# A change to a kernel

A Trainium2 kernel in Tile for eight cores. Each change is traced through the code before it is run; then its result is given, and at the end why.

## The inputs

From the reference program:

~~~python
kernel_name = 'mk_macaron_d1_jaxref_r8_150ebf'
_drawn_inputs = setup_float32
def setup_float32(seed: int=0):
    np.random.seed(seed)
    _w = jnp.asarray
    def _L0_attn_setup():
        import jax, jax.numpy as jnp
        import numpy as np
        B, S, E = (2, 512, 128)
        H = 16
        W = 32
        def _chunk3(x):
            prev = jnp.pad(x[:, :-1], ((0, 0), (1, 0), (0, 0), (0, 0), (0, 0)))
            nxt = jnp.pad(x[:, 1:], ((0, 0), (0, 1), (0, 0), (0, 0), (0, 0)))
            return jnp.stack([prev, x, nxt], axis=-1)
        key = jax.random.key(0)
        ks = jax.random.split(key, 4)
        hs = jax.random.normal(ks[0], (B, S, E), jnp.float32)
        def lin(k):
            kw, kb = jax.random.split(k)
            return (jax.random.normal(kw, (E, E), jnp.float32) * 0.02, jax.random.normal(kb, (E,), jnp.float32) * 0.02)
        Wq, bq = lin(ks[1])
        Wk, bk = lin(ks[2])
        Wv, bv = lin(ks[3])
        return {'hidden_states': hs, 'Wq': Wq, 'bq': bq, 'Wk': Wk, 'bk': bk, 'Wv': Wv, 'bv': bv}
    _L0_attn_in = _L0_attn_setup()
    def _L0_ffn_setup():
        import jax, jax.numpy as jnp
        import numpy as np
        D_MODEL = 128
        N_EXPERTS = 8
        TOP_K = 2
        HIDDEN = 4 * D_MODEL
        key = jax.random.key(0)
        ks = jax.random.split(key, 6)
        B, S = (2, 256)
        x = jax.random.normal(ks[0], (B, S, D_MODEL), dtype=jnp.float32)
        shared_w1 = jax.random.normal(ks[1], (HIDDEN, D_MODEL), dtype=jnp.float32) * 0.02
        shared_w2 = jax.random.normal(ks[2], (D_MODEL, HIDDEN), dtype=jnp.float32) * 0.02
        experts_w1 = jax.random.normal(ks[3], (N_EXPERTS, HIDDEN, D_MODEL), dtype=jnp.float32) * 0.02
        experts_w2 = jax.random.normal(ks[4], (N_EXPERTS, D_MODEL, HIDDEN), dtype=jnp.float32) * 0.02
        gate_w = jax.random.normal(ks[5], (N_EXPERTS, D_MODEL), dtype=jnp.float32) * 0.02
        return {'x': x, 'shared_w1': shared_w1, 'shared_w2': shared_w2, 'experts_w1': experts_w1, 'experts_w2': experts_w2, 'gate_w': gate_w}
    _L0_ffn_in = _L0_ffn_setup()
    _d = {'L0_attn_hidden_states': _L0_attn_in['hidden_states'], 'L0_attn_Wq': _L0_attn_in['Wq'], 'L0_attn_bq': _L0_attn_in['bq'], 'L0_attn_Wk': _L0_attn_in['Wk'], 'L0_attn_bk': _L0_attn_in['bk'], 'L0_attn_Wv': _L0_attn_in['Wv'], 'L0_attn_bv': _L0_attn_in['bv'], 'L0_ffn_shared_w1': _L0_ffn_in['shared_w1'], 'L0_ffn_shared_w2': _L0_ffn_in['shared_w2'], 'L0_ffn_experts_w1': _L0_ffn_in['experts_w1'], 'L0_ffn_experts_w2': _L0_ffn_in['experts_w2'], 'L0_ffn_gate_w': _L0_ffn_in['gate_w']}
    _x0 = _d['L0_attn_hidden_states']
    _d['L0_attn_hidden_states'] = jax.random.normal(jax.random.fold_in(jax.random.key(0), 1), (2, 1024, 128), dtype=_x0.dtype)
    del _x0
    return _d
def setup_float32(seed=0):
    import zlib
    import numpy as np
    out = dict(_drawn_inputs(seed))
    spreads = {}
    factors = {'L0_attn_Wq': 8.0,
     'L0_attn_bq': 26.34,
     'L0_attn_Wk': 8.0,
     'L0_attn_bk': 64.0,
     'L0_attn_bv': 2.703}
    for name, (base, spread) in spreads.items():
        noise = np.random.default_rng([zlib.crc32(name.encode()), seed]).standard_normal(out[name].shape)
        drawn = base * np.exp(spread * noise) if base else spread * noise
        out[name] = jnp.asarray(drawn.astype(out[name].dtype))
    for name, factor in factors.items():
        out[name] = (out[name] * factor).astype(out[name].dtype)
    return out
def setup_inputs():
    return {k: jnp.asarray(v).astype(jnp.bfloat16) for k, v in setup_float32(0).items()}
~~~

## The kernel

This version passes the check below.

~~~python
import numpy as np
import ml_dtypes
from concourse import bass, mybir
BF = mybir.dt.bfloat16
F32 = mybir.dt.float32
ALU = mybir.AluOpType
ACTF = mybir.ActivationFunctionType
AX = mybir.AxisListType
ENG = mybir.EngineType
NEG = -1.0e30
EPS = 1e-5
SCALE = float(1.0 / np.sqrt(8.0))
CH = {"A": [2, 3, 4, 5], "B": [0, 1, 6, 7]}
def input_shard_spec():
    return {"L0_attn_hidden_states": ("core_a", ("core_b", "hbm"), None)}
def _tables():
    bf = ml_dtypes.bfloat16
    c = np.zeros((128, 768), np.float32)
    c[:, :128] = np.eye(128)
    for g in range(4):
        for k in range(4):
            c[32 * g + k, 128 + k * 96 : 128 + (k + 1) * 96] = 1.0
        for i in range(32):
            for h in range(4):
                c[32 * g + i, 512 + h * 32 + i] = 1.0
    for q in range(128):
        h = (q // 8) % 4
        c[q, 640 + 32 * h : 672 + 32 * h] = 1.0
    r = np.zeros((8, 128, 448), np.float32)
    for p in range(8):
        beg, end = p % 4 == 0, p % 4 == 3
        m = np.zeros((2, 32, 96), np.float32)
        for i in range(32):
            if beg:
                m[0, i, : 32 - i] = NEG
            if end:
                m[1, i, 95 - i :] = NEG
        for g in range(4):
            r[p, 32 * g : 32 * g + 32, :96] = m[0]
            r[p, 32 * g : 32 * g + 32, 96:192] = m[1]
        fl = np.ones(192, np.float32)
        if beg:
            fl[:32] = 0
        if end:
            fl[160:] = 0
        r[p, 0, 192:384] = fl - 1.0
        r[p, :, 384:416] = fl[0]
        r[p, :, 416:448] = fl[191]
    return c.astype(bf), r.astype(bf)
def kernel(tc, ins, outs):
    nc = tc.nc
    x = ins["L0_attn_hidden_states"][:, :, :].rearrange("b s d -> (b s) d")
    outr = outs[0][:, :, :].rearrange("b s d -> (b s) d").rearrange("(r q p t) d -> q p r (t d)", r=8, q=4, t=2)
    cnp, rnp = _tables()
    c_dram = nc.inline_tensor(cnp, name="c_tab")
    r_dram = nc.inline_tensor(rnp, name="r_tab")
    V, S, T, G = nc.vector, nc.scalar, nc.tensor, nc.gpsimd
    with (
        tc.sbuf_pool(name="const", bufs=1) as const,
        tc.sbuf_pool(name="work", bufs=3) as work,
        tc.psum_pool(name="psf", bufs=5) as psf,
        tc.psum_pool(name="psm", bufs=3) as psm,
        tc.manual_schedule(engines={ENG.PE, ENG.Activation, ENG.SP, ENG.DVE, ENG.Pool}),
    ):
        def bank(name, dt=F32, pool=None):
            pool = pool or psm
            return pool.tile([128, 512] if dt == F32 else [128, 1024], dt, name=name, tag="ps" + pool.name)
        def ct(shape, dt, name):
            return const.tile(shape, dt, name=name)
        xt = {k: ct([128, 128], BF, f"x{k}") for k in "BA"}
        nc.sync.dma_start(
            out=xt["B"][:], in_=x.rearrange("(q p) d -> q p d", q=4)[0:4:3, :, :]
        )
        nc.sync.dma_start(out=xt["A"][:], in_=x[64:192, :])
        sw = ct([128, 2, 512], BF, "sw")
        nc.scalar.dma_start(out=sw[:, 0, :], in_=ins["L0_ffn_shared_w1"][:, :].rearrange("(p j) d -> p (j d)", j=4))
        nc.scalar.dma_start(out=sw[:, 1, :], in_=ins["L0_ffn_shared_w2"][:, :])
        ident = ct([128, 128], BF, "ident")
        G.dma_start(out=ident[:], in_=c_dram[:, 0:128])
        gw = ct([8, 128], BF, "gw")
        G.dma_start(out=gw[:], in_=ins["L0_ffn_gate_w"][:, :])
        ew1, ew2 = ins["L0_ffn_experts_w1"], ins["L0_ffn_experts_w2"]
        swT = ct([128, 2, 512], BF, "swT")
        w1T = [[swT[:, 0, j * 128 : j * 128 + 128] for j in range(4)]]
        w2T = [[swT[:, 1, j * 128 : j * 128 + 128] for j in range(4)]]
        for a in range(0, 8, 2):
            t1 = ct([128, 1, 1024], BF, f"w1T{a}")
            t2 = ct([128, 4, 256], BF, f"w2T{a}")
            nc.sync.dma_start_transpose(out=t1[:], in_=ew1[a : a + 2, :, :].rearrange("e h d -> (e h) d"))
            nc.sync.dma_start_transpose(out=t2[:], in_=ew2[a : a + 2, :, :].rearrange("e d h -> (e d) h"))
            for i in range(2):
                w1T.append([t1[:, 0, i * 512 + j * 128 : i * 512 + j * 128 + 128] for j in range(4)])
                w2T.append([t2[:, j, i * 128 : i * 128 + 128] for j in range(4)])
        zero = ct([128, 512], BF, "zero")
        V.memset(zero[:], 0.0)
        mhalf = ct([128, 1], F32, "mhalf")
        G.memset(mhalf[:], -0.5)
        epst = ct([128, 1], F32, "epst")
        V.memset(epst[:], EPS)
        one = ct([1, 128], BF, "one")
        V.memset(one[:], 1.0)
        warm = ct([128, 1], F32, "warm")
        S.activation(warm[:], zero[:, 0:1], ACTF.Silu)
        def keep_busy(n, w=512):
            pw = bank("pw", pool=psf)
            for _ in range(n):
                T.matmul(pw[:, :w], lhsT=zero[:, :128], rhs=zero[:, :w], start=True, stop=True)
        keep_busy(6)
        class Ln:
            def __init__(self, xin):
                self.x = xin
                self.st = work.tile([128, 6], F32, name="st")
                self.mv = work.tile([128, 2], F32, name="mv")
                self.rs = work.tile([128, 1], F32, name="rs")
            def stats(self):
                V.bn_stats(self.st[:], self.x)
            def aggr(self):
                V.bn_aggr(self.mv[:], self.st[:])
            def rstd(self):
                V.tensor_scalar_add(self.rs[:], self.mv[:, 1:2], EPS)
                G.tensor_tensor(self.rs[:], self.rs[:], mhalf[:], ALU.pow)
            def std(self):
                S.activation(self.rs[:], self.mv[:, 1:2], ACTF.Sqrt, bias=epst[:])
            def recip(self):
                V.reciprocal(self.rs[:], self.rs[:])
            def norm(self):
                self.xn = work.tile([128, 128], BF, name="xn")
                V.tensor_scalar(self.xn[:], self.x, self.mv[:, 0:1], self.rs[:, 0:1], ALU.subtract, ALU.mult)
            def flip(self):
                pt = bank("pt", BF)
                T.transpose(pt[:, :128], self.xn[:], ident[:])
                return pt[:, :128]
        gwT = ct([128, 8], BF, "gwT")
        def gates(xs, name):
            R = []
            for k, xnT in xs:
                p = bank("plg")
                T.matmul(p[:, :8], lhsT=xnT, rhs=gwT[:], start=True, stop=True)
                l = work.tile([128, 8], F32, name="l")
                V.tensor_copy(l[:], p[:, :8])
                R.append([k, l])
            for r in R:
                v = work.tile([128, 8], F32, name="v")
                V.max(v[:], r[1][:])
                r.append(v)
            for r in R:
                d = work.tile([128, 1], F32, name="d")
                V.tensor_sub(d[:], r[2][:, 0:1], r[2][:, 1:2])
                r.append(d)
            return R, name
        def gates_tanh(st):
            for r in st[0]:
                th = work.tile([128, 1], F32, name="th")
                S.activation(th[:], r[3][:], ACTF.Tanh, scale=0.5)
                r[3] = th
        def gates_end(st):
            R, name = st
            for r in R:
                k, l, v, th = r
                h2 = work.tile([128, 1], F32, name="h2")
                V.tensor_scalar(h2[:], th[:], -0.25, 0.25, ALU.mult, ALU.add)
                a = work.tile([128, 8], F32, name="a")
                V.tensor_scalar(a[:], l[:], v[:, 0:1], th[:, 0:1], ALU.is_ge, ALU.mult)
                r += [h2, a]
            for k, l, v, th, h2, a in R:
                V.tensor_scalar(a[:], a[:], 0.5, h2[:, 0:1], ALU.mult, ALU.add)
            out = {}
            for k, l, v, th, h2, a in R:
                g = ct([128, 8], F32, f"{name}{k}")
                V.scalar_tensor_tensor(g[:], l[:], v[:, 1:2], a[:], ALU.is_ge, ALU.mult)
                out[k] = g
            return out
        class Ffn:
            def __init__(self, lead=2):
                self.q, self.lead = [], lead
            def push(self, e, xnT, acc_in, acc_out, g):
                hp = bank("hp", pool=psf)
                for j in range(4):
                    T.matmul(hp[:, j * 128 : (j + 1) * 128], lhsT=w1T[e][j], rhs=xnT, start=True, stop=True)
                s = work.tile([128, 512], BF, name="s", bufs=4)
                S.activation(s[:], hp[:], ACTF.Silu)
                self.q.append((e, s, acc_in, acc_out, g))
                if len(self.q) > self.lead:
                    self.pop()
            def pop(self):
                e, s, acc_in, acc_out, g = self.q.pop(0)
                eo = bank("eo", pool=psf)
                for j in range(4):
                    T.matmul(eo[:, :128], lhsT=s[:, j * 128 : (j + 1) * 128], rhs=w2T[e][j], start=j == 0, stop=j == 3)
                sc = 0.5 if e == 0 else g()[:, e - 1 : e]
                V.scalar_tensor_tensor(acc_out, eo[:, :128], sc, acc_in, ALU.mult, ALU.add)
        xnT = {k: ct([128, 128], BF, f"xnT{k}") for k in "BA"}
        acc1 = {k: ct([128, 128], F32, f"acc1{k}") for k in "BA"}
        lnB, lnA = Ln(xt["B"][:]), Ln(xt["A"][:])
        lnB.stats()
        lnB.aggr()
        lnB.rstd()
        lnA.stats()
        lnA.aggr()
        lnB.norm()
        lnA.rstd()
        def prep_shared(m):
            p = bank("psw", BF, pool=psf)
            for j in range(4):
                src = sw[:, 0, j * 128 : (j + 1) * 128] if m == 0 else sw[:, 1, :].rearrange("p (a j) -> p j a", j=4)[:, j, :]
                T.transpose(p[:, j * 128 : (j + 1) * 128], src, ident[:])
            S.copy(swT[:, m, :], p[:, :512])
        prep_shared(0)
        ptB = lnB.flip()
        V.tensor_copy(xnT["B"][:], ptB)
        prep_shared(1)
        wn = ct([128, 3, 128], BF, "wn")
        for i, n in enumerate("qkv"):
            G.dma_start(out=wn[:, i, :], in_=ins[f"L0_attn_W{n}"][:, :])
        brow = ct([1, 3, 128], BF, "brow")
        for i, n in enumerate("qkv"):
            G.dma_start(out=brow[:, i, :], in_=ins[f"L0_attn_b{n}"][:].rearrange("(o p) -> o p", o=1))
        pid = nc.gpsimd.partition_id()
        cst = ct([128, 768], BF, "cst")
        G.dma_start(out=cst[:, 128:768], in_=c_dram[:, 128:768])
        hot = cst[:, 512:640]
        hmask = cst[:, 640:768].rearrange("p (o h q) -> p o h q", o=1, h=4)
        rk = ct([128, 448], BF, "rk")
        G.dma_start(out=rk[:], in_=r_dram[bass.ds(pid, 1), :, :].rearrange("a p c -> (a p) c"))
        absent = rk[0:1, 192:384]
        vaug = {k: ct([96, 4, 16, 9], BF, f"vaug{k}") for k in "AB"}
        mx = {k: ct([128, 4, 32], BF, f"mx{k}") for k in "AB"}
        for k in "AB":
            G.memset(vaug[k][:], 1.0)
            G.memset(mx[k][:], 0.0)
        wT = ct([128, 3, 128], BF, "wT")
        bcv = ct([128, 130], F32, "bcv")
        bc, bvb = bcv[:, 0:2], bcv[:, 2:130]
        f1 = Ffn()
        gt = {}
        gst = None
        for e in range(9):
            for k in "BA":
                if e == 0 and k == "A":
                    lnA.norm()
                    ptA = lnA.flip()
                    V.tensor_copy(xnT["A"][:], ptA)
                    p = bank("pg", BF)
                    T.transpose(p[:, :8], gw[:], ident[:8, :8])
                    V.tensor_copy(gwT[:], p[:, :8])
                f1.push(e, xnT[k][:], xt[k][:] if e == 0 else acc1[k][:], acc1[k][:], (lambda k=k: gt[k]))
                if e == 0 and k == "A":
                    gst = gates([(q, xnT[q][:]) for q in "BA"], "g1")
                    gates_tanh(gst)
                if e == 1 and k == "A":
                    gt = gates_end(gst)
            if e == 3:
                p = bank("pwq", BF)
                for i in range(3):
                    T.transpose(p[:, i * 128 : (i + 1) * 128], wn[:, i, :], ident[:])
                V.tensor_copy(wT[:], p[:, :384].rearrange("p (i c) -> p i c", i=3))
        x2T = ct([128, 256], BF, "x2T")
        x2E = ct([128, 192], BF, "x2E")
        hb = ct([128, 2, 32], BF, "hb")
        ev = ct([128, 8, 64], BF, "ev")
        with tc.collective(replica_groups=[list(range(8))], shared_outs=[ev[:]], sems=1) as cc:
            (recv,) = cc.sems
            lnB, lnA = Ln(acc1["B"][:]), Ln(acc1["A"][:])
            f1.pop()
            lnB.stats()
            f1.pop()
            lnB.aggr()
            lnB.std()
            lnA.stats()
            lnA.aggr()
            lnA.std()
            S.activation(warm[:], zero[:, 0:1], ACTF.Exp)
            p = bank("pbc")
            for i in range(2):
                T.matmul(p[:, i : i + 1], lhsT=brow[:, i, :], rhs=one[:, 0:1], start=True, stop=True)
            T.matmul(p[:, 2:130], lhsT=one[:], rhs=brow[:, 2, :], start=True, stop=True)
            lnB.recip()
            lnA.recip()
            lnB.norm()
            lnA.norm()
            keep_busy(4)
            ptB = lnB.flip()
            V.tensor_copy(x2E[:, 32:160], ptB)
            ptA = lnA.flip()
            V.tensor_copy(x2T[:, 64:192], ptA)
            V.tensor_copy(hb[:], x2E[:, 32:160].rearrange("p (a t) -> p a t", a=4)[:, 0:4:3, :])
            S.copy(bcv[:], p[:, 0:130])
            pqA = bank("pq")
            T.matmul(pqA[:, :128], lhsT=brow[:, 0, :], rhs=one[:], start=True, stop=False)
            cc.remote_dma_broadcast_einops(
                ev[:], hb[:].rearrange("p a t -> p (a t)"), remote_sem=recv, repeat="R p f -> S p R f"
            )
            G.tensor_copy(x2T[:, 0:64], x2E[:, 32:96])
            G.tensor_copy(x2T[:, 192:256], x2E[:, 96:160])
            cc.wait_inc(recv, 16, acquire=[ev[:]])
        kT = ct([128, 256], BF, "kT")
        kE = ct([128, 192], BF, "kE")
        qbd = {k: ct([128, 4, 4, 32], BF, f"qbd{k}") for k in "AB"}
        qs = ct([128, 4, 1, 32], BF, "qs")
        def project_q(k):
            p = pqA if k == "A" else bank("pq")
            rhs = x2T[:, 64:192] if k == "A" else x2E[:, 32:160]
            T.matmul(p[:, :128], lhsT=wT[:, 0, :], rhs=rhs, start=k == "B", stop=True)
            q = p[:, :128].rearrange("p (c o q) -> p c o q", c=4, o=1)
            if k == "B":
                S.activation(qs[:], q, ACTF.Identity, bias=bcv[:, 0:1])
                q = qs[:]
            return q
        def mask_q(k, q):
            (V if k == "A" else G).tensor_tensor(
                qbd[k][:], q.to_broadcast([128, 4, 4, 32]), hmask.to_broadcast([128, 4, 4, 32]), ALU.mult
            )
        def win(c, t, tE):
            if c == 0:
                return tE[:, 0:96]
            if c == 7:
                return tE[:, 96:192]
            return t[:, 32 * (c - 1) : 32 * (c - 1) + 96]
        def project_v(k):
            p = bank("pv")
            for i, c in enumerate(CH[k]):
                edge = {0: 0, 7: 1}.get(c)
                o = p[:96, i * 128 : (i + 1) * 128]
                T.matmul(o, lhsT=win(c, x2T, x2E), rhs=wT[:, 2, :], start=k == "A" or i == 0, stop=k == "A")
                if edge is not None:
                    T.matmul(
                        o, lhsT=absent[:, edge * 96 : edge * 96 + 96], rhs=brow[:, 2, :], start=False, stop=i == 3
                    )
            S.copy(vaug[k][:, :, :, 0:8], p[:96, :].rearrange("p (c h d) -> p c h d", c=4, h=16))
        def q_rows(k, r, i):
            return qbd[k][r, i, :, :].rearrange("p h q -> p (h q)")
        def max_mm(k, g):
            r = slice(32 * g, 32 * g + 32)
            pa = bank("pa", pool=psf)
            for i, c in enumerate(CH[k]):
                edge = {0: 0, 7: 1}.get(c)
                o = pa[:, i * 96 : (i + 1) * 96]
                if edge is not None:
                    T.matmul(o, lhsT=hot[r, :], rhs=rk[r, edge * 96 : edge * 96 + 96], start=True, stop=False)
                T.matmul(o, lhsT=q_rows(k, r, i), rhs=win(c, kT, kE)[r, :], start=edge is None, stop=True)
            return pa
        def max_red(k, g, pa):
            V.tensor_reduce(mx[k][:, g, 0:4], pa[:, :384].rearrange("p (c k) -> p c k", c=4), AX.X, ALU.max)
        P = {k: [ct([96, 4, 128], BF, f"P{k}{g}") for g in range(4)] for k in "AB"}
        nm = {k: [ct([128, 128], BF, f"nm{k}{u}") for u in range(2)] for k in "AB"}
        def score_mm(k, g):
            r = slice(32 * g, 32 * g + 32)
            pb = bank("pb", pool=psf)
            for i, c in enumerate(CH[k]):
                edge = {0: 0, 7: 1}.get(c)
                o = pb[:96, i * 128 : (i + 1) * 128]
                T.matmul(o, lhsT=win(c, kT, kE)[r, :], rhs=q_rows(k, r, i), start=i == 0, stop=False)
                if edge is not None:
                    T.matmul(o, lhsT=rk[r, edge * 96 : edge * 96 + 96], rhs=hot[r, :], start=False, stop=False)
            return pb
        def flip_max(k, u):
            pm = bank("pm", BF)
            r = slice(64 * u, 64 * u + 64)
            T.transpose(
                pm[r, :128], mx[k][:, 2 * u : 2 * u + 2, :].rearrange("p g c -> p (g c)"), ident[:],
                tile_position=(0, 64 * u),
            )
            return pm
        def neg_max(k, u, pm):
            r = slice(64 * u, 64 * u + 64)
            V.tensor_scalar_mul(nm[k][u][r, :], pm[r, :128], -1.0)
        def exp_pair(k, u, pb):
            for g in (2 * u, 2 * u + 1):
                r = slice(32 * g, 32 * g + 32)
                for i in range(4):
                    T.matmul(
                        pb[g][:96, i * 128 : (i + 1) * 128], lhsT=cst[r, 128 + i * 96 : 128 + (i + 1) * 96],
                        rhs=nm[k][u][r, :], start=False, stop=i == 3,
                    )
            for g in (2 * u, 2 * u + 1):
                S.activation(P[k][g][:].rearrange("p c k -> p (c k)"), pb[g][:96, :], ACTF.Exp, scale=SCALE)
        acc2 = {k: ct([128, 128], F32, f"acc2{k}") for k in "BA"}
        def pv_mm(k):
            po = bank("po")
            for g in range(4):
                for h in range(4 * g, 4 * g + 4):
                    for i in range(4):
                        T.matmul(
                            po[32 * i : 32 * i + 32, h * 9 : h * 9 + 9],
                            lhsT=P[k][g][:, i, (h % 4) * 32 : (h % 4) * 32 + 32],
                            rhs=vaug[k][:, i, h, :], start=True, stop=True,
                            tile_position=(0, 32 * i),
                        )
            return po
        def pv_rec(k, po):
            pov = po[:, :144].rearrange("p (h d) -> p h d", d=9)
            rec = work.tile([128, 16, 1], F32, name="rec")
            V.reciprocal(rec[:], pov[:, :, 8:9])
            return pov, rec
        def pv_mul(pov, rec):
            at = work.tile([128, 16, 8], F32, name="at")
            V.tensor_tensor(at[:], pov[:, :, 0:8], rec[:].to_broadcast([128, 16, 8]), ALU.mult)
            return at
        def pv_add(k, at):
            V.tensor_add(acc2[k][:], at[:].rearrange("p h d -> p (h d)"), acc1[k][:])
        mask_q("A", project_q("A"))
        p = bank("pk")
        T.matmul(p[:, 0:64], lhsT=wT[:, 1, :], rhs=x2E[:, 32:96], start=True, stop=True)
        T.matmul(p[:, 192:256], lhsT=wT[:, 1, :], rhs=x2E[:, 96:160], start=True, stop=True)
        T.matmul(p[:, 64:192], lhsT=wT[:, 1, :], rhs=x2T[:, 64:192], start=True, stop=True)
        S.activation(kT[:], p[:, :256], ACTF.Identity, bias=bcv[:, 1:2])
        keep_busy(2)
        q = project_q("B")
        lo, hi = (pid + 7) % 8, (pid + 1) % 8
        G.tensor_tensor(
            x2E[:, 0:32], ev[:, bass.ds(lo, 1), 32:64].rearrange("p a t -> p (a t)"), rk[:, 384:416], ALU.mult
        )
        G.tensor_tensor(
            x2E[:, 160:192], ev[:, bass.ds(hi, 1), 0:32].rearrange("p a t -> p (a t)"), rk[:, 416:448], ALU.mult
        )
        mask_q("B", q)
        for k in "AB":
            G.tensor_tensor(acc1[k][:], acc1[k][:], bvb, ALU.add)
        pa = [max_mm("A", g) for g in range(4)]
        pb = {0: score_mm("A", 0)}
        project_v("A")
        max_red("A", 0, pa[0])
        max_red("A", 1, pa[1])
        pb[1] = score_mm("A", 1)
        p = bank("pke")
        T.matmul(p[:, :192], lhsT=wT[:, 1, :], rhs=x2E[:], start=True, stop=False)
        T.matmul(p[:, :192], lhsT=brow[:, 1, :], rhs=absent, start=False, stop=True)
        S.activation(kE[:], p[:, :192], ACTF.Identity, bias=bcv[:, 1:2])
        max_red("A", 2, pa[2])
        pm = flip_max("A", 0)
        project_v("B")
        neg_max("A", 0, pm)
        max_red("A", 3, pa[3])
        pb[2] = score_mm("A", 2)
        pa = [max_mm("B", 0)]
        exp_pair("A", 0, pb)
        max_red("B", 0, pa[0])
        pb[3] = score_mm("A", 3)
        pm = flip_max("A", 1)
        pa.append(max_mm("B", 1))
        neg_max("A", 1, pm)
        max_red("B", 1, pa[1])
        exp_pair("A", 1, pb)
        pa.append(max_mm("B", 2))
        pm = flip_max("B", 0)
        max_red("B", 2, pa[2])
        neg_max("B", 0, pm)
        pa.append(max_mm("B", 3))
        max_red("B", 3, pa[3])
        pb = {0: score_mm("B", 0), 1: score_mm("B", 1)}
        exp_pair("B", 0, pb)
        pm = flip_max("B", 1)
        poA = pv_mm("A")
        neg_max("B", 1, pm)
        pb[2] = score_mm("B", 2)
        pb[3] = score_mm("B", 3)
        exp_pair("B", 1, pb)
        lnA, lnB = Ln(acc2["A"][:]), Ln(acc2["B"][:])
        pov, rec = pv_rec("A", poA)
        at = pv_mul(pov, rec)
        pv_add("A", at)
        lnA.stats()
        lnA.aggr()
        lnA.rstd()
        x3T = {k: ct([128, 128], BF, f"x3T{k}") for k in "BA"}
        keep_busy(4)
        lnA.norm()
        V.tensor_copy(x3T["A"][:], lnA.flip())
        acc3 = {k: ct([128, 128], F32, f"acc3{k}") for k in "BA"}
        mine = {k: ct([128, 128], BF, f"mine{k}") for k in "BA"}
        f2 = Ffn()
        g2 = {}
        def push2(k, e):
            f2.push(
                e, x3T[k][:], acc2[k][:] if e == 0 else acc3[k][:],
                mine[k][:] if e == 8 else acc3[k][:], (lambda k=k: g2[k][k]),
            )
        def gather(k):
            every = ct([64, 8, 2, 128], BF, f"every{k}")
            with tc.collective(replica_groups=[list(range(8))], shared_outs=[every[:]], sems=1) as cc:
                (recv,) = cc.sems
                cc.remote_dma_broadcast_einops(
                    every[:], mine[k][:].rearrange_multi_partition("(p t) f -> p t f", t=2), remote_sem=recv,
                    repeat="R p t f -> S p R t f",
                )
                cc.wait_inc(recv, 16, acquire=[every[:]])
            src = every[:].rearrange("p r t f -> p r (t f)")
            nc.sync.dma_start(out=outr[1 if k == "A" else 0, :, :, :], in_=src[0:32, :, :])
            (nc.sync if k == "A" else nc.scalar).dma_start(
                out=outr[2 if k == "A" else 3, :, :, :], in_=src[32:64, :, :]
            )
        push2("A", 0)
        gst = gates([("A", x3T["A"][:])], "g2")
        gates_tanh(gst)
        push2("A", 1)
        g2["A"] = gates_end(gst)
        poB = pv_mm("B")
        pov, rec = pv_rec("B", poB)
        at = pv_mul(pov, rec)
        pv_add("B", at)
        lnB.stats()
        lnB.aggr()
        lnB.rstd()
        for e in range(2, 9):
            push2("A", e)
            if e == 3:
                lnB.norm()
                V.tensor_copy(x3T["B"][:], lnB.flip())
            if e == 4:
                gst = gates([("B", x3T["B"][:])], "g2")
                gates_tanh(gst)
            if e == 5:
                g2["B"] = gates_end(gst)
        for e in range(9):
            push2("B", e)
            if e == 2:
                gather("A")
        f2.pop()
        f2.pop()
        gather("B")
~~~

## The check

Each version is built for the chip and then run in the instruction-level simulator with its race detector on. The run must end, and the outputs must be finite and agree with the reference within bounds. A version can fail by a data race, a semaphore race, a deadlock, NaN or inf, wrong values, a read of memory that it has not written, or a refusal by the build. The simulator fills memory that was never written with NaN and refuses most reads of bytes that still belong to an earlier tile. Tile gives a tile its slot at its first write; tiles of one tag take their slots in the order in which the code first writes them, while other ready work may be reordered; a deadlock over slots is found when the kernel is built. The race detector takes semaphore waits and drains, with what follows from them, as order. Queue order serves between TensorE's matmuls and transposes, except in the row-tile case below; on another engine it does not order a compute instruction's write after an earlier compute instruction's read, whatever the distance. It also counts as data races, when nothing orders them, two engines on one PSUM bank and 32-partition quadrant, reads included; two matmuls from different row tiles of one tiling mode into one bank and quadrant; and two Pool instructions in which different Q7 cores both read or both write the same 16 partitions, the cores being counted from each operand's start partition. A wait on an engine's compute instruction covers its earlier compute instructions. Most reads of SBUF or PSUM bytes last written under another tensor's name are refused, padding included.

## Change 1, to the kernel above

~~~diff
--- before.py
+++ after.py
@@ -19,7 +19,7 @@
     c[:, :128] = np.eye(128)
     for g in range(4):
         for k in range(4):
-            c[32 * g + k, 128 + k * 96 : 128 + (k + 1) * 96] = 1.0
+            c[32 * g + k, 128 + k * 96 : 128 + (k + 1) * 96] = -1.0
         for i in range(32):
             for h in range(4):
                 c[32 * g + i, 512 + h * 32 + i] = 1.0
@@ -97,7 +97,9 @@
         G.memset(mhalf[:], -0.5)
         epst = ct([128, 1], F32, "epst")
         V.memset(epst[:], EPS)
-        one = ct([1, 128], BF, "one")
+        one = ct([128, 128], BF, "one")
+        brow = ct([128, 3, 128], BF, "brow")
+        G.memset(brow[:], 0.0)
         V.memset(one[:], 1.0)
         warm = ct([128, 1], F32, "warm")
         S.activation(warm[:], zero[:, 0:1], ACTF.Silu)
@@ -212,9 +214,8 @@
         wn = ct([128, 3, 128], BF, "wn")
         for i, n in enumerate("qkv"):
             G.dma_start(out=wn[:, i, :], in_=ins[f"L0_attn_W{n}"][:, :])
-        brow = ct([1, 3, 128], BF, "brow")
         for i, n in enumerate("qkv"):
-            G.dma_start(out=brow[:, i, :], in_=ins[f"L0_attn_b{n}"][:].rearrange("(o p) -> o p", o=1))
+            G.dma_start(out=brow[0:1, i, :], in_=ins[f"L0_attn_b{n}"][:].rearrange("(o p) -> o p", o=1))
         pid = nc.gpsimd.partition_id()
         cst = ct([128, 768], BF, "cst")
         G.dma_start(out=cst[:, 128:768], in_=c_dram[:, 128:768])
@@ -222,7 +223,7 @@
         hmask = cst[:, 640:768].rearrange("p (o h q) -> p o h q", o=1, h=4)
         rk = ct([128, 448], BF, "rk")
         G.dma_start(out=rk[:], in_=r_dram[bass.ds(pid, 1), :, :].rearrange("a p c -> (a p) c"))
-        absent = rk[0:1, 192:384]
+        absent = rk[:, 192:384]
         vaug = {k: ct([96, 4, 16, 9], BF, f"vaug{k}") for k in "AB"}
         mx = {k: ct([128, 4, 32], BF, f"mx{k}") for k in "AB"}
         for k in "AB":
@@ -326,7 +327,13 @@
                     T.matmul(
                         o, lhsT=absent[:, edge * 96 : edge * 96 + 96], rhs=brow[:, 2, :], start=False, stop=i == 3
                     )
-            S.copy(vaug[k][:, :, :, 0:8], p[:96, :].rearrange("p (c h d) -> p c h d", c=4, h=16))
+            return p
+        def copy_v(k, p):
+            o, i = vaug[k][:, :, :, 0:8], p[:96, :].rearrange("p (c h d) -> p c h d", c=4, h=16)
+            if k == "A":
+                S.copy(o, i)
+            else:
+                V.tensor_copy(o, i)
         def q_rows(k, r, i):
             return qbd[k][r, i, :, :].rearrange("p h q -> p (h q)")
         def max_mm(k, g):
@@ -341,8 +348,9 @@
             return pa
         def max_red(k, g, pa):
             V.tensor_reduce(mx[k][:, g, 0:4], pa[:, :384].rearrange("p (c k) -> p c k", c=4), AX.X, ALU.max)
+            flip_max(k, g)
         P = {k: [ct([96, 4, 128], BF, f"P{k}{g}") for g in range(4)] for k in "AB"}
-        nm = {k: [ct([128, 128], BF, f"nm{k}{u}") for u in range(2)] for k in "AB"}
+        nm = {k: [ct([128, 32], BF, f"nm{k}{g}") for g in range(4)] for k in "AB"}
         def score_mm(k, g):
             r = slice(32 * g, 32 * g + 32)
             pb = bank("pb", pool=psf)
@@ -353,27 +361,18 @@
                 if edge is not None:
                     T.matmul(o, lhsT=rk[r, edge * 96 : edge * 96 + 96], rhs=hot[r, :], start=False, stop=False)
             return pb
-        def flip_max(k, u):
-            pm = bank("pm", BF)
-            r = slice(64 * u, 64 * u + 64)
-            T.transpose(
-                pm[r, :128], mx[k][:, 2 * u : 2 * u + 2, :].rearrange("p g c -> p (g c)"), ident[:],
-                tile_position=(0, 64 * u),
-            )
-            return pm
-        def neg_max(k, u, pm):
-            r = slice(64 * u, 64 * u + 64)
-            V.tensor_scalar_mul(nm[k][u][r, :], pm[r, :128], -1.0)
-        def exp_pair(k, u, pb):
-            for g in (2 * u, 2 * u + 1):
-                r = slice(32 * g, 32 * g + 32)
-                for i in range(4):
+        def flip_max(k, g):
+            V.transpose(nm[k][g][:], mx[k][:, g, :])
+        def exp_g(k, g, pb):
+            for i in range(4):
+                for u in range(4):
+                    r = slice(32 * u, 32 * u + 32)
                     T.matmul(
-                        pb[g][:96, i * 128 : (i + 1) * 128], lhsT=cst[r, 128 + i * 96 : 128 + (i + 1) * 96],
-                        rhs=nm[k][u][r, :], start=False, stop=i == 3,
+                        pb[:96, i * 128 + 32 * u : i * 128 + 32 * u + 32],
+                        lhsT=cst[r, 128 + i * 96 : 128 + (i + 1) * 96], rhs=nm[k][g][r, :],
+                        start=False, stop=i == 3 and u == 3,
                     )
-            for g in (2 * u, 2 * u + 1):
-                S.activation(P[k][g][:].rearrange("p c k -> p (c k)"), pb[g][:96, :], ACTF.Exp, scale=SCALE)
+            S.activation(P[k][g][:].rearrange("p c k -> p (c k)"), pb[:96, :], ACTF.Exp, scale=SCALE)
         acc2 = {k: ct([128, 128], F32, f"acc2{k}") for k in "BA"}
         def pv_mm(k):
             po = bank("po")
@@ -418,43 +417,41 @@
             G.tensor_tensor(acc1[k][:], acc1[k][:], bvb, ALU.add)
         pa = [max_mm("A", g) for g in range(4)]
         pb = {0: score_mm("A", 0)}
-        project_v("A")
+        pvA = project_v("A")
         max_red("A", 0, pa[0])
         max_red("A", 1, pa[1])
-        pb[1] = score_mm("A", 1)
         p = bank("pke")
         T.matmul(p[:, :192], lhsT=wT[:, 1, :], rhs=x2E[:], start=True, stop=False)
         T.matmul(p[:, :192], lhsT=brow[:, 1, :], rhs=absent, start=False, stop=True)
-        S.activation(kE[:], p[:, :192], ACTF.Identity, bias=bcv[:, 1:2])
+        exp_g("A", 0, pb[0])
+        pb[1] = score_mm("A", 1)
+        exp_g("A", 1, pb[1])
+        copy_v("A", pvA)
+        V.tensor_scalar_add(kE[:], p[:, :192], bcv[:, 1:2])
         max_red("A", 2, pa[2])
-        pm = flip_max("A", 0)
-        project_v("B")
-        neg_max("A", 0, pm)
         max_red("A", 3, pa[3])
         pb[2] = score_mm("A", 2)
         pa = [max_mm("B", 0)]
-        exp_pair("A", 0, pb)
+        exp_g("A", 2, pb[2])
+        pb[3] = score_mm("A", 3)
+        pa.append(max_mm("B", 1))
+        exp_g("A", 3, pb[3])
         max_red("B", 0, pa[0])
-        pb[3] = score_mm("A", 3)
-        pm = flip_max("A", 1)
-        pa.append(max_mm("B", 1))
-        neg_max("A", 1, pm)
         max_red("B", 1, pa[1])
-        exp_pair("A", 1, pb)
         pa.append(max_mm("B", 2))
-        pm = flip_max("B", 0)
+        pb[0] = score_mm("B", 0)
+        exp_g("B", 0, pb[0])
         max_red("B", 2, pa[2])
-        neg_max("B", 0, pm)
+        pvB = project_v("B")
+        poA = pv_mm("A")
         pa.append(max_mm("B", 3))
         max_red("B", 3, pa[3])
-        pb = {0: score_mm("B", 0), 1: score_mm("B", 1)}
-        exp_pair("B", 0, pb)
-        pm = flip_max("B", 1)
-        poA = pv_mm("A")
-        neg_max("B", 1, pm)
+        pb[1] = score_mm("B", 1)
+        exp_g("B", 1, pb[1])
         pb[2] = score_mm("B", 2)
+        exp_g("B", 2, pb[2])
         pb[3] = score_mm("B", 3)
-        exp_pair("B", 1, pb)
+        exp_g("B", 3, pb[3])
         lnA, lnB = Ln(acc2["A"][:]), Ln(acc2["B"][:])
         pov, rec = pv_rec("A", poA)
         at = pv_mul(pov, rec)
@@ -462,6 +459,7 @@
         lnA.stats()
         lnA.aggr()
         lnA.rstd()
+        copy_v("B", pvB)
         x3T = {k: ct([128, 128], BF, f"x3T{k}") for k in "BA"}
         keep_busy(4)
         lnA.norm()
@@ -503,13 +501,13 @@
         lnB.rstd()
         for e in range(2, 9):
             push2("A", e)
-            if e == 3:
+            if e == 5:
                 lnB.norm()
                 V.tensor_copy(x3T["B"][:], lnB.flip())
-            if e == 4:
+            if e == 6:
                 gst = gates([("B", x3T["B"][:])], "g2")
                 gates_tanh(gst)
-            if e == 5:
+            if e == 7:
                 g2["B"] = gates_end(gst)
         for e in range(9):
             push2("B", e)
~~~

### Trace

1. The diff, hunk by hunk.
   - `_tables`: the selector block of `c` (rows 32g+k, columns 128+96k onward) becomes -1.0.
   - `one` becomes [128,128]. `brow` becomes [128,3,128], is allocated earlier and zeroed by Pool.
   - The bias DMAs now write `brow[0:1, i, :]`.
   - `absent` becomes `rk[:, 192:384]`.
   - `project_v` returns its bank `p`; `copy_v` evacuates it, on ScalarE for A and VectorE for B.
   - `max_red` ends with `flip_max(k, g)`. `nm` becomes four [128,32] tiles per k.
   - `flip_max` is a VectorE 32x32 transpose from SBUF to SBUF. `neg_max` and `exp_pair` go, and `exp_g` adds 16 matmuls per bank `pb` (tag of `psf`).
   - The main sequence is reordered, and `kE` is written by VectorE.
   - `copy_v("B", pvB)` comes after `lnA.rstd()`. B's norm, gates and gate end move to e == 5, 6, 7.

2. Bias operands. Do rows 1..127 contribute anything? `G.memset(brow[:], 0.0)` writes every row, then the DMAs write row 0 under the same name, and Tile tracks that write-after-write. `one` is fully set. `lhsT=brow[:, i, :], rhs=one[:, 0:1]` sums 128 rows of which 127 are zero, giving the bias. The broadcast `lhsT=one[:], rhs=brow[:, 2, :]` gives row 0 on every partition. For `absent`, `r = np.zeros(...)` leaves rows 1..127 of columns 192:384 zero, and `rk` is loaded whole. The values are unchanged, and each of these contractions now spans all 128 rows. Closed.

3. Transposed maxima. `V.transpose(nm[k][g][:], mx[k][:, g, :])` works on 32x32 blocks, as the Trainium skill's VectorE page says of the DVE transpose. [128,32] is four such blocks, so nm[32u+c, j] = mx[32u+j, g, c]. Columns 4..31 of `mx` are zero from `G.memset(mx[k][:], 0.0)`, so nothing unwritten is read. Both operands are bf16 in SBUF. `flip_max` is defined later in the function than `max_red`, but before the first call of `max_red`. Closed.

4. Arithmetic of `exp_g`. For chunk i and block u, `cst[r, 128 + i * 96 : ...]` is -1 only in row 32u+i. The product is therefore -nm[32u+i, j] on all 96 rows, in columns i*128+32u+j. Query row 32u+j of `pa` is the same (h q) index as that column of `pb`, because both come from `q_rows`. The first trip (i=0, u=0) fills columns 0..31, a middle trip (i=2, u=1) columns 288..319, and the last (i=3, u=3) columns 480..511. The score matmul's `start=i == 0` cleared the bank and set every column, so each of these accumulates. The values are right if every write lands in order.

5. Row tiles in that bank. Which PE rows does each matmul use? `score_mm(k, g)` takes `win(...)[r, :]` and `q_rows(k, r, i)` with r = 32g..32g+31, so every write to bank `pb` comes from row tile g; its edge matmul, with `rk[r, ...]` and `hot[r, :]`, does too. Before the change, `exp_pair` kept the same r = 32g for `pb[g]`, so one bank saw one row tile only. Now the loop has `for u in range(4): r = slice(32 * u, 32 * u + 32)`, with lhsT and rhs both sliced at r.
   For `exp_g("A", 0, pb[0])`: i=0,u=0 is row tile 0 into partitions 0..95, columns 0..31. u=1 is row tile 32, the same bank, the same partitions, columns 32..63. u=2 is row tile 64, u=3 is row tile 96. Then i=1,u=0 is row tile 0 again.
   All have K=32 and output M=96, so they share one tiling mode and differ only in row position.

6. Does anything order them? The PSUM page of the Trainium skill says different row tiles may not access one bank at the same time and that software must synchronise them; it measured a collision between row tiles of one mode in one bank and quadrant. Disjoint columns do not help, since a different address in the same bank and quadrant still collides.
   Could an inserted wait stand between u=0 and u=1? Both read the same `nm[k][g]` and `cst`, so the wait for the transpose is met by the first matmul. Consecutive trips hold no other engine's instruction. For two TensorE writes within one tensor Tile gives queue order only, and queue order does not serve across row tiles. TensorE completing matmuls in program order does not remove the overlap of concurrent row tiles. The suspicion stands: u=0 against u=1 in quadrants 0..2 of the `pb` bank is unordered, on all schedules.

7. A second pair. For g=0, `score_mm("A", 0)` uses row tile 0 over all 512 columns, and `exp_g` at u=1 adds to columns 32..63 from row tile 32. Between them stand the `project_v("A")` and `pke` matmuls and the wait on `nm`. That wait follows `max_mm`, issued before the score matmuls, so it does not cover them. For later groups `exp_g` comes directly after `score_mm`: `pb[1]` is written by row tile 32, then by u=0 at row tile 0.

8. Slots. `psf` has 5: four `pa` plus `pb[0]`. `pb[1]` needs `pa[0]` freed by `max_red("A", 0)`, which needs only `max_mm`. Then `pb[2]` takes a freed `pa` slot, `pa` of B0 the next, and `exp_g` of each A group comes before the later allocations that need its slot. `psm` has 3: `pvA` and `pke` are evacuated by `copy_v` and the `kE` add; later `pvB` and `poA` are held while `lnA.flip` takes the third. No cycle forms, so the build does not stop here.

9. Remaining places. `kE` on VectorE reads one PSUM input with a [P,1] fp32 scalar and writes SBUF; that is legal, and it precedes `max_mm("B", 0)` in the code. `copy_v("B")` comes before `pv_mm("B")`. The gate end at e=7 comes before B's pushes and their pops. `project_v("B")` reads K=128 in every matmul, so its bank has no row-tile mixture. `pv_mm` is unchanged.

10. Weighing. Values, slots, operand legality and initialisation hold. The fault found is the sixteen matmuls of `exp_g`, which send row tiles 0, 32, 64 and 96 into one PSUM bank and the same quadrants with no wait between them. It is present in each of the eight calls and does not depend on timing. The forecast is that the race detector reports it first at the `exp_g("A", 0, pb[0])` matmuls.

Verdict before the run: it fails with a data race (chance of passing: 5 in 100).

### Result

The version failed with a data race.

~~~text
concourse.bass_interp.WorkerRaceCondition: Worker process crashed during simulation: 2 (exit code 1), 3 (exit code 1), 4 (exit code 1), 5 (exit code 1), 6 (exit code 1), 7 (exit code 1), 8 (exit code 1)
Worker 2 raised bass_rust.PsumBankConflict: PSUM bank conflict (core 1): PE WRITE(pb_605) and the earlier PE WRITE(pb_605) both use PSUM bank 0, partitions 0-31, and nothing orders them: the earlier instruction is PE instruction #420 and engine PE is only synchronized with PE instructions through #374. PSUM collision: two Tensor Engine matmuls from different row tiles (stationary operands at SBUF partitions 0 and 32, tiling mode 32x128) write the same PSUM bank quadrant (partitions 0-95 and 0-95) without ordering. The PE array runs different row tiles of one tiling mode concurrently; on trn2 t [cut]
Prior Instruction I-622 :  PE Matmult wait:S[DVE_88]>=61 out=[dt.float32@pb_605_set:[[512, 96], [1, 32]]] in=[dt.bfloat16@nmA0_557_set:[[32, 32], [1, 32]], dt.bfloat16@cst_200_set+128:[[768, 32], [1, 96]]] start_tensor_calc=False stop_tensor_calc=False tile_size=(32, 128) tile_position=(0, 0) ldweights=False  layer=timed_kernel
Current Instruction I-623 :  PE Matmult out=[dt.float32@pb_605_set+32:[[512, 96], [1, 32]]] in=[dt.bfloat16@nmA0_557_set+1024:[[32, 32], [1, 32]], dt.bfloat16@cst_200_set+24704:[[768, 32], [1, 96]]] start_tensor_calc=False stop_tensor_calc=False tile_size=(32, 128) tile_position=(32, 0) ldweights=False  layer=timed_kernel
Prior Instruction Traceback:
File "kernel.py", line 426, in kernel
exp_g("A", 0, pb[0])
File "kernel.py", line 370, in exp_g
T.matmul(
~~~

## Trying a fix

Steps 5 and 6 found this fault: I-622 and I-623 are the u=0 and u=1 matmuls of `exp_g("A", 0, pb[0])`, positions (0, 0) and (32, 0), both writing `pb_605`. A repair must leave no second K=32 row tile in that bank; selectors spanning K=128 do.

~~~diff
--- before.py
+++ after.py
@@ -16,9 +16,9 @@
 def _tables():
     bf = ml_dtypes.bfloat16
-    c = np.zeros((128, 768), np.float32)
+    c = np.zeros((128, 2304), np.float32)
     c[:, :128] = np.eye(128)
     for g in range(4):
         for k in range(4):
-            c[32 * g + k, 128 + k * 96 : 128 + (k + 1) * 96] = -1.0
+            c[32 * g + k, 768 + (4 * g + k) * 96 : 768 + (4 * g + k + 1) * 96] = -1.0
         for i in range(32):
             for h in range(4):
@@ -218,6 +218,6 @@
             G.dma_start(out=brow[0:1, i, :], in_=ins[f"L0_attn_b{n}"][:].rearrange("(o p) -> o p", o=1))
         pid = nc.gpsimd.partition_id()
-        cst = ct([128, 768], BF, "cst")
-        G.dma_start(out=cst[:, 128:768], in_=c_dram[:, 128:768])
+        cst = ct([128, 2304], BF, "cst")
+        G.dma_start(out=cst[:, 128:2304], in_=c_dram[:, 128:2304])
         hot = cst[:, 512:640]
         hmask = cst[:, 640:768].rearrange("p (o h q) -> p o h q", o=1, h=4)
@@ -367,8 +367,7 @@
             for i in range(4):
                 for u in range(4):
-                    r = slice(32 * u, 32 * u + 32)
                     T.matmul(
                         pb[:96, i * 128 + 32 * u : i * 128 + 32 * u + 32],
-                        lhsT=cst[r, 128 + i * 96 : 128 + (i + 1) * 96], rhs=nm[k][g][r, :],
+                        lhsT=cst[:, 768 + (4 * u + i) * 96 : 768 + (4 * u + i + 1) * 96], rhs=nm[k][g][:],
                         start=False, stop=i == 3 and u == 3,
                     )
~~~

Each selector holds -1 only in row 32u+i, so the K=128 sum is still -nm[32u+i, j]. All sixteen writes share one full-height tile, and the K=32 score matmuls belong to another tiling mode, as K=1 beside K=128 did in the passing kernel. `cst` grows by 3072 bytes per partition, which the listed tiles leave room for. Slots and instruction order stay as built. The remaining risk is a later fault that the first crash hid. Chance of passing: 88 in 100.

The patched version passed the check.

The run confirms that the patch cures the race; it was not run on a chip. The cause says "A repair must leave no second K=32 row tile in that bank"; waits between those tiles would also be a repair. The change's transposes, tiles and sixteen matmuls per bank stay. Given up is the overlap of four row tiles, since each matmul now spans all 128 rows. Columns 128 to 511 of `cst` are loaded but unused.

## Why change 1 failed

Software must order matmuls from different row tiles of one tiling mode that write one PSUM bank and quadrant; the rule comes from the message and the Trainium skill's PSUM page. Before the change, `exp_pair` took the selector and `nm` at r = 32g, the row tile that `score_mm` used for `pb[g]`.

The hazard is real on a chip too: the page measured error 1004 at four or more fp32 columns per matmul, and each here writes 32.

The trace in hindsight. The forecast before the first run was right; steps 5 and 6 decided it. Step 4 is inexact in "cleared the bank and set every column": the matmul with `start=i == 0` clears the bits and sets those of its own 128 columns, and the four score matmuls together set all 512, so the step's conclusion stands. Step 7 is false in "For later groups `exp_g` comes directly after `score_mm`": that holds for A1 and B0 to B3, but `max_mm("B", 0)` stands before `exp_g("A", 2, pb[2])` and `max_mm("B", 1)` before `exp_g("A", 3, pb[3])`. Step 8 is false in "later `pvB` and `poA` are held while `lnA.flip` takes the third": `pv_mul` and `copy_v("B", pvB)`, their last reads, precede `lnA.norm()`, which the flip needs. The result settles that the build finds no slot cycle. Step 7's second pair, score against `exp_g`, was not the one reported; the patched version lacks it, since its `exp_g` matmuls are not 32-row tiles.

To carry over. When matmuls take fewer than all 128 rows of the array, as 32-row slices of the stationary operand do here, check that all matmuls of one tiling mode writing one PSUM bank and quadrant share a row tile or have a wait or an explicit drain between them; disjoint columns and TensorE queue order do not suffice.
